# Waits in front of the prologue's quadratic row sums (`small_rows2`), which read the squared key and query planes

A Trainium2 kernel in raw Bass, reviewed for correctness before it was run.

## The reference

~~~python
import numpy as np
import jax
import jax.numpy as jnp
def _softmax(x, axis=-1):
    return jax.nn.softmax(x, axis=axis)
def _gelu(x):
    return jax.nn.gelu(x, approximate=True)
def _silu(x):
    return jax.nn.silu(x)
def _sigmoid(x):
    return jax.nn.sigmoid(x)
def _layernorm(x, axis=-1, eps=1e-05):
    m = jnp.mean(x, axis=axis, keepdims=True)
    v = jnp.var(x, axis=axis, keepdims=True)
    return (x - m) / jnp.sqrt(v + eps)
def _scatter_add(tgt, idx, src, axis=0):
    return tgt.at[idx].add(src)
def _segment_sum(src, seg, n):
    return jax.ops.segment_sum(src, seg, n)
kernel_name = 'mk_prb_d1_jaxref_r8_d39e0a'
def setup_inputs(seed: int=0):
    np.random.seed(seed)
    _w = jnp.asarray
    def _L0_attn_setup():
        import jax, jax.numpy as jnp
        import numpy as np
        NUM_BUCKETS = 63
        def _rp_bucket(N):
            rel = jnp.arange(N)[None, :] - jnp.arange(N)[:, None]
            half = NUM_BUCKETS // 2
            return (jnp.clip(rel, -half, half) + half).astype(jnp.int32)
        key = jax.random.key(seed)
        ks = jax.random.split(key, 7)
        B, N, C, H = (4, 128, 128, 16)
        hd = C // H
        g = lambda k, shp, sc: jax.random.normal(k, shp, jnp.float32) * sc
        return {'x': g(ks[0], (B, N, C), 1.0), 'w_qkv': g(ks[1], (3 * C, C), C ** (-0.5)), 'w_proj': g(ks[2], (C, C), C ** (-0.5)), 'b_proj': jnp.zeros((C,), jnp.float32), 'rpe_q_table': g(ks[3], (H, hd, NUM_BUCKETS), 0.02), 'rpe_k_table': g(ks[4], (H, hd, NUM_BUCKETS), 0.02), 'rpe_v_table': g(ks[5], (H, NUM_BUCKETS, hd), 0.02)}
    _L0_attn_in = _L0_attn_setup()
    def _L0_ffn_setup():
        import jax, jax.numpy as jnp
        import numpy as np
        E = 64
        K = 6
        CAP = 64
        ROUTE_SCALE = 1.0
        key = jax.random.key(seed)
        ks = jax.random.split(key, 9)
        B, S, D, I = (2, 128, 128, 88)
        SI = 2 * I
        s = 0.02
        return {'x': jax.random.normal(ks[0], (B, S, D), jnp.float32), 'gate_w': jax.random.normal(ks[1], (E, D), jnp.float32) * s, 'gate_b': jnp.zeros((E,), jnp.float32), 'w1': jax.random.normal(ks[2], (E, I, D), jnp.float32) * s, 'w2': jax.random.normal(ks[3], (E, D, I), jnp.float32) * s, 'w3': jax.random.normal(ks[4], (E, I, D), jnp.float32) * s, 'ws1': jax.random.normal(ks[5], (SI, D), jnp.float32) * s, 'ws2': jax.random.normal(ks[6], (D, SI), jnp.float32) * s, 'ws3': jax.random.normal(ks[7], (SI, D), jnp.float32) * s}
    _L0_ffn_in = _L0_ffn_setup()
    _d = {'L0_attn_x': _L0_attn_in['x'], 'L0_attn_w_qkv': _L0_attn_in['w_qkv'], 'L0_attn_w_proj': _L0_attn_in['w_proj'], 'L0_attn_b_proj': _L0_attn_in['b_proj'], 'L0_attn_rpe_q_table': _L0_attn_in['rpe_q_table'], 'L0_attn_rpe_k_table': _L0_attn_in['rpe_k_table'], 'L0_attn_rpe_v_table': _L0_attn_in['rpe_v_table'], 'L0_ffn_gate_w': _L0_ffn_in['gate_w'], 'L0_ffn_gate_b': _L0_ffn_in['gate_b'], 'L0_ffn_w1': _L0_ffn_in['w1'], 'L0_ffn_w2': _L0_ffn_in['w2'], 'L0_ffn_w3': _L0_ffn_in['w3'], 'L0_ffn_ws1': _L0_ffn_in['ws1'], 'L0_ffn_ws2': _L0_ffn_in['ws2'], 'L0_ffn_ws3': _L0_ffn_in['ws3']}
    _x0 = _d['L0_attn_x']
    _d['L0_attn_x'] = jax.random.normal(jax.random.fold_in(jax.random.key(seed), 1), (4, 1024, 128), dtype=_x0.dtype)
    del _x0
    return _d
def reference(L0_attn_x, L0_attn_w_qkv, L0_attn_w_proj, L0_attn_b_proj, L0_attn_rpe_q_table, L0_attn_rpe_k_table, L0_attn_rpe_v_table, L0_ffn_gate_w, L0_ffn_gate_b, L0_ffn_w1, L0_ffn_w2, L0_ffn_w3, L0_ffn_ws1, L0_ffn_ws2, L0_ffn_ws3):
    def _L0_attn_ref(x, w_qkv, w_proj, b_proj, rpe_q_table, rpe_k_table, rpe_v_table):
        import jax, jax.numpy as jnp
        import numpy as np
        NUM_BUCKETS = 63
        def _rp_bucket(N):
            rel = jnp.arange(N)[None, :] - jnp.arange(N)[:, None]
            half = NUM_BUCKETS // 2
            return (jnp.clip(rel, -half, half) + half).astype(jnp.int32)
        B, N, C = x.shape
        H = rpe_k_table.shape[0]
        hd = C // H
        scale = hd ** (-0.5)
        qkv = (x @ w_qkv.T).reshape(B, N, 3, H, hd).transpose(2, 0, 3, 1, 4)
        q, k, v = (qkv[0] * scale, qkv[1], qkv[2])
        attn = jnp.einsum('bhid,bhjd->bhij', q, k)
        rp = _rp_bucket(N)
        idx = rp[None, None]
        qL = jnp.einsum('bhid,hdm->bhim', q, rpe_k_table)
        attn = attn + jnp.take_along_axis(qL, idx, axis=-1)
        kL = jnp.einsum('bhjd,hdm->bhjm', k * scale, rpe_q_table)
        attn = attn + jnp.swapaxes(jnp.take_along_axis(kL, idx, axis=-1), 2, 3)
        attn = jax.nn.softmax(attn, axis=-1)
        out = jnp.einsum('bhij,bhjd->bhid', attn, v)
        a_t = attn.transpose(2, 3, 0, 1)
        S = jax.vmap(lambda a, seg: jax.ops.segment_sum(a, seg, num_segments=NUM_BUCKETS))(a_t, rp)
        out = out + jnp.einsum('inbh,hnd->bhid', S, rpe_v_table)
        x_out = out.transpose(0, 2, 1, 3).reshape(B, N, C)
        return x_out @ w_proj.T + b_proj
    def _L0_ffn_ref(x, gate_w, gate_b, w1, w2, w3, ws1, ws2, ws3):
        import jax, jax.numpy as jnp
        import numpy as np
        E = 64
        K = 6
        CAP = 64
        ROUTE_SCALE = 1.0
        shape = x.shape
        D = shape[-1]
        xf = x.reshape(-1, D)
        T = xf.shape[0]
        scores = jax.nn.softmax(xf @ gate_w.T, axis=-1)
        _, idx = jax.lax.top_k(scores + gate_b, K)
        weights = jnp.take_along_axis(scores, idx, axis=1) * ROUTE_SCALE
        flat_e = idx.reshape(-1)
        order = jnp.argsort(flat_e)
        se = flat_e[order]
        counts = jnp.bincount(flat_e, length=E)
        starts = jnp.cumsum(counts) - counts
        pos = jnp.arange(T * K) - starts[se]
        tok = order // K
        xb = jnp.zeros((E, CAP, D), xf.dtype).at[se, pos].set(xf[tok], mode='drop')
        h = jax.nn.silu(jnp.einsum('ecd,eid->eci', xb, w1)) * jnp.einsum('ecd,eid->eci', xb, w3)
        yb = jnp.einsum('eci,edi->ecd', h, w2)
        valid = (pos < CAP).astype(xf.dtype)
        contrib = yb[se, jnp.minimum(pos, CAP - 1)]
        wf = weights.reshape(-1)[order] * valid
        y = jnp.zeros_like(xf).at[tok].add(contrib * wf[:, None])
        z = jax.nn.silu(xf @ ws1.T) * (xf @ ws3.T) @ ws2.T
        return (y + z).reshape(shape)
    x = L0_attn_x
    xn = _layernorm(x, axis=-1)
    x = x + _L0_attn_ref(xn, L0_attn_w_qkv, L0_attn_w_proj, L0_attn_b_proj, L0_attn_rpe_q_table, L0_attn_rpe_k_table, L0_attn_rpe_v_table) + _L0_ffn_ref(xn, L0_ffn_gate_w, L0_ffn_gate_b, L0_ffn_w1, L0_ffn_w2, L0_ffn_w3, L0_ffn_ws1, L0_ffn_ws2, L0_ffn_ws3)
    return x
_drawn_inputs = setup_inputs
def setup_inputs(seed=0):
    import zlib
    import numpy as np
    out = dict(_drawn_inputs(seed))
    spreads = {'L0_attn_b_proj': (0.0, 0.367), 'L0_ffn_gate_b': (0.0, 0.8)}
    factors = {'L0_attn_rpe_q_table': 39.96,
     'L0_attn_rpe_k_table': 64.0,
     'L0_attn_rpe_v_table': 16.493,
     'L0_ffn_gate_w': 8.0,
     'L0_ffn_w1': 8.0,
     'L0_ffn_w2': 8.0,
     'L0_ffn_w3': 8.0,
     'L0_ffn_ws1': 8.0,
     'L0_ffn_ws2': 8.0,
     'L0_ffn_ws3': 8.0}
    for name, (base, spread) in spreads.items():
        noise = np.random.default_rng([zlib.crc32(name.encode()), seed]).standard_normal(out[name].shape)
        drawn = base * np.exp(spread * noise) if base else spread * noise
        out[name] = jnp.asarray(drawn.astype(out[name].dtype))
    for name, factor in factors.items():
        out[name] = (out[name] * factor).astype(out[name].dtype)
    return out
~~~

## The kernel before

This version failed with a data race:

~~~text
RaceCondition: Single-core race (core 0)
READ(ksq) without proper synchronization with prior op WRITE(ksq) which is Pool instruction #37, but this READ is only synchronized with Pool instructions through #34.
Prior Instruction I-28477 :  PL TensorTensor wait:S[p_hi]>=13 out=[dt.bfloat16@ksq_set+1024:[[2048, 128], [1, 512]]] in=[dt.bfloat16@plk0_set:[[1536, 128], [1, 512]], dt.bfloat16@plk0_set:[[1536, 128], [1, 512]]] op=AluOpType.mult  update:S[p_sq0]++1
Current Instruction I-248 :  PE Matmult out=[dt.float32@ps_set+263168:[[4096, 32], [1, 512]]] in=[dt.bfloat16@ksq_set+1024:[[2048, 128], [1, 512]], dt.bfloat16@cst_set+32:[[192, 128], [1, 32]]] start_tensor_calc=False stop_tensor_calc=True tile_size=(128, 32) tile_position=(0, 64)  update:S[p_pe]++1
~~~

Parts that the change does not touch are left out, as marked.

~~~python
import concourse.bass as bass
from concourse import mybir
from concourse.alu_op_type import AluOpType as ALU
from contextlib import ExitStack
F32 = mybir.dt.float32
BF16 = mybir.dt.bfloat16
F16 = mybir.dt.float16
U32 = mybir.dt.uint32
I32 = mybir.dt.int32
ACT = mybir.ActivationFunctionType
AX = mybir.AxisListType
SCALE = 8.0 ** -0.5
SHIFT = 64.0
SPAN = 134.0
WG = (5, 7, 8, 10, 12, 13, 15, 17, 18)
W0 = {3: (0, 1), 4: (2, 3), 5: (4, 5), 6: (6, 7, 8)}
EX = (4, 5, 7, 20, 22, 24, 27, 29)
SEL0, SELS = 8, 6
MO0, MOS, MOP = 184, 10, (2, 5, 7, 8, 10)
class Count:
    def __init__(self, sem):
        self.sem, self.v = sem, 0
# ... lines 23 to 50 left out
BITS = ("cst", "qc", "kc", "klc", "ekc", "cz")
KR = 108
ORDER = (0, 2, 4, 6, 1, 3, 5, 7)
LATE = (0, 2, 1, 3, 4, 6, 5, 7)
def build(nc, I, S, out):
    NH = 16
    I = {n: v.bitcast(BF16) if n in BITS else v for n, v in I.items()}
    RING, ACG = 8, 1
    CUTS = (256, 512, 768)
    root = ExitStack()
    with root:
        def sb(name, shape, dt, ctx=None):
            return (ctx or root).enter_context(nc.sbuf_tensor(name, shape, dt))
        def count(name):
            return Count(root.enter_context(nc.semaphore(name)))
        ps = root.enter_context(nc.psum_tensor("ps", [128, 8, 512], F32))
# ... lines 67 to 69 left out
        EKQ = [sb(f"EKQ{i}", [128, 2, 192], BF16) for i in range(2)]
        ident = sb("ident", [128, 128], F32)
        vr = sb("vr", [128, 32, 8], F32)
        RAB = [sb(f"RAB{i}", [128, 280], F32) for i in range(2)]
# ... lines 74 to 104 left out
        xnc = [sb(f"xnc{i}", [128, 4, 128], F32, pro) for i in range(2)]
        pl = [[sb(f"pl{w}{i}", [128, 3, 512], BF16, pro) for i in range(2)] for w in "kq"]
        rd = [[sb(f"rd{w}{i}", [128, 512], F32, pro)[:, :] for i in range(2)] for w in "kq"]
        tp = sb("tp", [128, 12, 512], BF16, pro)
        tm = sb("tm", [128, 12, 512], BF16, pro)
        prod = sb("prod", [128, 4, 512], BF16, pro)
        ksq = sb("ksq", [128, 4, 512], BF16, pro)
        qsq = sb("qsq", [128, 4, 512], BF16, pro)
        tr = [sb(f"tr{i}", [128, 512], F32, pro) for i in range(4)]
        vS = sb("vS", [128, 16, 32, 8], F32, pro)
# ... lines 115 to 132 left out
        cst = sb("cst", [128, 192], BF16, pro)
        fold = sb("fold", [128, 4, 32], F32, pro)
        kyr = sb("kyr", [128, 512], F32, pro)
        sm = sb("sm", [128, 64], F32, pro)
# ... lines 137 to 144 left out
        ws13 = wB[:, 529:913].rearrange("p (w c) -> p w c", w=3)
        ones2 = cst[:, 0:64].rearrange("p (a b) -> p a b", a=2)
        idb = cst[:, 64:192]
        RX = Sf[:, 0:386]
# ... lines 149 to 163 left out
        o_xn = [pcount(f"o_xn{i}") for i in range(2)]
        o_pl = [[pcount(f"o_pl{w}{i}") for i in range(2)] for w in "kq"]
        o_sc = [pcount(f"o_sc{i}") for i in range(2)]
        o_za = [pcount(f"o_za{i}") for i in range(2)]
# ... lines 168 to 171 left out
        for j in range(8):
# ... lines 173 to 176 left out
            if j == 1:
                WB = load(wB[:, :], I["wB"], ldB)
                load(ws2[:, :, :], I["ws2"], ldB)
                WB = load(cst[:, :], I["cst"], ldB)
# ... lines 181 to 209 left out
        def norm_x(j):
            i, c = j % 2, ORDER[j]
            for t in range(4):
                T = 4 * j + t
# ... lines 214 to 217 left out
        def transpose_x(j):
# ... lines 219 to 221 left out
            for t in range(4):
                m["tr", j] = PE.put(lambda e, t=t: e.transpose(ps[:, k, 128 * t:128 * t + 128], xnc[i][:, t], ident[:, :]), after=a, sig=s_tr)
                a = []
            m["xt", j] = AC.put(lambda e: e.activation(xnT[:, 512 * c:512 * c + 512], ps[:, k, :], ACT.Copy), after=[m["tr", j]], sig=s_xt)
            release(k, 1, m["xt", j])
        W2 = ((0, 1.0, ksq), (1, SCALE, qsq))
        def project(j):
            i, c = j % 2, ORDER[j]
            cs = slice(512 * c, 512 * c + 512)
            for w, sc_, sq in W2:
                k, free = take()
                m["pk", w, j] = k
                kq = PE.put(lambda e, w=w, k=k: e.matmul(ps[:, k, :], wkq[:, 128 * w:128 * w + 128], xnT[:, cs], start=True, stop=True), after=[WA, m["xt", j]] + free, sig=s_kq)
                m["hi", w] = AC.put(lambda e, w=w, k=k, sc_=sc_: e.activation(pl[w][i][:, 0, :], ps[:, k, :], ACT.Copy, scale=sc_),
                                    after=[kq, m.get(("opl", w, j - 2)), m.get(("prod", j - 2)), m.get(("sq", w, j - 2))], sig=s_hi)
                r1 = m["r1", w] = DVE.put(lambda e, w=w, k=k, sc_=sc_: e.scalar_tensor_tensor(rd[w][i], ps[:, k, :], sc_, pl[w][i][:, 0, :], ALU.mult, ALU.subtract),
                                          after=[m["hi", w], m.get(("lo", w, j - 2))], sig=s_r1)
                release(k, 1, r1)
        def project_parts(j):
# ... lines 241 to 243 left out
            old = [m.get(("rowsD", 0))] if j >= 4 else []
            for w, sc_, sq in W2:
                mid = AC.put(lambda e, w=w: e.activation(pl[w][i][:, 1, :], rd[w][i], ACT.Copy), after=[m["r1", w], m.get(("opl", w, j - 2))], sig=s_mid)
                lo = m["lo", w, j] = POOL.put(lambda e, w=w: e.tensor_tensor(pl[w][i][:, 2, :], rd[w][i], pl[w][i][:, 1, :], ALU.subtract), after=[mid, m.get(("opl", w, j - 2))], sig=s_lo)
                dst = S["kP" if w == 0 else "qP"][:, :, cs].rearrange("x p c -> p x c")
                m["opl", w, j] = SP.put(lambda e, w=w, dst=dst: e.dma_start(dst, pl[w][i][:, :, :]), after=[lo], sig=o_pl[w][i], n=16)
            for w, sc_, sq in W2:
                a, d, h_ = [m["hi", w]] + old, sq[:, b, :], pl[w][i][:, 0, :]
                if j < 7:
                    m["sq", w, j] = POOL.put(lambda e, d=d, h_=h_: e.tensor_tensor(d, h_, h_, ALU.mult), after=a, sig=s_sq[0])
                elif w == 0:
                    m["sq", w, j] = AC.put(lambda e, d=d, h_=h_: e.activation(d, h_, ACT.Square), after=a, sig=s_sq[1])
                else:
                    m["sq", w, j] = DVE.put(lambda e, d=d, h_=h_: e.tensor_tensor(d, h_, h_, ALU.mult), after=a, sig=s_sq[2])
        def project_prod(j):
            i, b = j % 2, ORDER[j] // 2
            old = [m.get(("rowsD", 0))] if j >= 4 else []
            m["prod", j] = DVE.put(lambda e: e.scalar_tensor_tensor(prod[:, b, :], pl[0][i][:, 0, :], rk31, pl[1][i][:, 0, :], ALU.add, ALU.mult), after=[m["hi", 0], m["hi", 1], WB] + old, sig=s_prod)
        def values(j):
            c = ORDER[j]
            for hb in range(2):
                k, free = take()
                for t in range(2):
                    T = 4 * c + 2 * hb + t
                    vg = PE.put(lambda e, t=t, T=T, k=k: e.matmul(ps[:, k, 192 * t:192 * t + 192], xnT[:, 128 * T:128 * T + 128], wvg, start=t == 0, stop=t == 1), after=[WA, m["xt", j]] + free, sig=s_vg)
                T = 4 * c + 2 * hb
                src = ps[:, k, 0:384].rearrange("p (t x) -> p t x", t=2)
# ... lines 271 to 273 left out
        def up(n):
# ... lines 275 to 278 left out
            for w in range(3):
                k, free = take()
                pk.append((k, PE.put(lambda e, k=k, w=w: e.matmul(ps[:, k, :], ws13[:, w, :], xnT[:, cs], start=True, stop=True), after=[WB, m["xt", j]] + free, sig=s_f1)))
            (ka, fa), (kb, fb), (kc, fc) = pk
            old = m.get(("fh", n - 1))
# ... lines 284 to 300 left out
                    r = 96 if hf else 128
                    m["z", n] = PE.put(lambda e, t=t, hf=hf, r=r: e.matmul(ps[:, k, 128 * t:128 * t + 128], fh[i][0:r, hf, 128 * t:128 * t + 128], ws2[0:r, hf, :], start=t == 0 and hf == 0, stop=t == 3 and hf == 1),
                                       after=[m["fh", n], WB] + free, sig=s_z)
            m["za", n] = DVE.put(lambda e: e.tensor_tensor(za[i][:, :, :].rearrange("p a b -> p (a b)"), ps[:, k, :], xs[:, j].rearrange("p a b -> p (a b)"), ALU.add),
                                 after=[m["z", n], m["xn", j], m.get(("oza", n - 2))], sig=s_za)
            release(k, 1, m["za", n])
            m["oza", n] = SP.put(lambda e: e.dma_start(S["acc"][512 * c:512 * c + 512, :].rearrange("(t p) d -> p t d", p=128), za[i][:, :, :]), after=[m["za", n]], sig=o_za[i], n=16)
        def rdve(fn, *after):
            return DVE.put(fn, after=after, sig=s_r)
        def router1(n):
            i, j = n % 2, LATE[n]
            a = rdve(lambda e: e.tensor_reduce(rmx[i][:, 0, :], lg[:, j], AX.X, ALU.max), m["lg", j], m.get(("rex", n - 2)))
            a = rdve(lambda e: e.tensor_scalar(rmx[i][:, 3, :], rmx[i][:, 0, :], -1.0, None, ALU.mult), a)
            for t in range(4):
                m["rex", n] = AC.put(lambda e, t=t: e.activation(sc[i][:, t, :], lg[:, j, t, :], ACT.Exp, bias=rmx[i][:, 3, t:t + 1]), after=[a, m.get(("osc", n - 2)), m.get(("rbi", n - 2))], sig=s_ra)
        def router2(n):
            i, c = n % 2, ORDER[LATE[n]]
            d = rdve(lambda e: e.tensor_reduce(rmx[i][:, 1, :], sc[i][:, :, :], AX.X, ALU.add), m["rex", n])
            d = rdve(lambda e: e.reciprocal(rmx[i][:, 2, :], rmx[i][:, 1, :]), d)
            for t in range(4):
                r = AC.put(lambda e, t=t: e.activation(sc[i][:, t, :], sc[i][:, t, :], ACT.Copy, scale=rmx[i][:, 2, t:t + 1]), after=[d], sig=s_ra)
            m["osc", n] = SP.put(lambda e: e.dma_start(S["xg"][512 * c:512 * c + 512, 128:192].rearrange("(t p) d -> p t d", p=128), sc[i][:, :, :]), after=[r], sig=o_sc[i], n=16)
            m["rbi", n] = POOL.put(lambda e: e.tensor_tensor(bi[i][:, :, :], sc[i][:, :, :], gateb.rearrange("p (o b) -> p o b", o=1).to_broadcast([128, 4, 64]), ALU.add),
                                   after=[r, WB, m.get(("rmk", n - 2))], sig=s_rp)
        def router3(n):
            i = n % 2
            for t in range(4):
                x = rdve(lambda e, t=t: e.max(v8[:, t, :], bi[i][:, t, :]), m["rbi", n], m.get("rmr"))
            x = rdve(lambda e: e.memset(v8[:, :, 6:8], 3e38), x)
            for t in range(4):
                m["rmr"] = rdve(lambda e, t=t: e.match_replace(rep[:, t, :], v8[:, t, :], bi[i][:, t, :], -3e38), x, m.get(("rmk", n - 1)))
            m["rmk", n] = rdve(lambda e: e.tensor_tensor(msk[n % 4][:, :, :], rep[:, :, :], bi[i][:, :, :], ALU.not_equal), m["rmr"], m.get(("rkt", n // 2 - 2)))
        def router4(n):
            k, free = take()
            d = 512 * ORDER[LATE[2 * n]]
            for x in range(2):
                for t in range(4):
                    m["rkt", n] = PE.put(lambda e, t=t, x=x: e.matmul(ps[64 * x:64 * x + 64, k, 128 * t:128 * t + 128], msk[(2 * n + x) % 4][:, t, :], idb, start=t == 0, stop=t == 3), after=[m["rmk", 2 * n + 1], WB] + free, sig=s_rpe)
            m["key"] = rdve(lambda e: e.scalar_tensor_tensor(keys[:, d:d + 512], kyr[:, :], float(-d), ps[:, k, :], ALU.add, ALU.mult), m["rkt", n], m["kyr"], m["rv"], m["rlen"])
            release(k, 1, m["key"])
        def fold_weights():
            a = dve(lambda e: e.tensor_scalar(bd, bd, SCALE, None, ALU.mult), WB)
            b = dve(lambda e: e.tensor_tensor(bd2[:, 0, :], bd[:, 0, :], bd[:, 1, :], ALU.subtract), a)
            b = dve(lambda e: e.tensor_tensor(bd2[:, 1, :], bd[:, 2, :], bd[:, 3, :], ALU.subtract), a)
            z = dve(lambda e: e.memset(fold[:, :, :], 0.0))
            yield
            k, free = take()
            for o, w, t in ((0, 0, bd[:, 0, :]), (16, 0, bd[:, 1, :]), (32, 1, bd[:, 2, :]), (48, 1, bd[:, 3, :]), (64, 1, bd2[:, 1, :]), (80, 0, bd2[:, 0, :]), (96, 1, bd[:, 4, :])):
                p = PE.put(lambda e, o=o, w=w, t=t: e.matmul(ps[:, k, o:o + 16], wn[:, w, :], t, start=o == 0, stop=o == 96), after=[WB, b] + free, sig=s_pe)
            yield
            m["fold"] = dve(lambda e: e.tensor_copy(fold[:, :, :].rearrange("p a b -> p (a b)")[:, 0:112], ps[:, k, 0:112]), p, z)
            release(k, 1, m["fold"])
        def near_tables():
            a = dve(lambda e: e.tensor_scalar(EKf[:, 0, :], RX[:, 0:192], RX[:, 384:385], SCALE, ALU.subtract, ALU.mult), RXm)
            a = dve(lambda e: e.tensor_scalar(EKf[:, 1, :], RX[:, 192:384], RX[:, 385:386], None, ALU.subtract), RXm)
            p3 = lambda p: EKp.rearrange("p (w x) c -> p w x c", w=2)[:, :, p, :]
            h = AC.put(lambda e: e.activation(p3(0), EKf, ACT.Copy), after=[a], sig=s_act)
            yield
            r = dve(lambda e: e.tensor_tensor(EKf, EKf, p3(0), ALU.subtract), h)
            h = AC.put(lambda e: e.activation(p3(1), EKf, ACT.Copy), after=[r], sig=s_act)
            yield
            m["ek"] = dve(lambda e: e.tensor_tensor(p3(2), EKf, p3(1), ALU.subtract), h)
            for s in range(3):
                for x in range(3):
                    p = (x + s) % 3
                    src = view(EKp[:, p, :], [[192 * (3 + x - p), 2], [1, 192]])
                    dst = S["EKQ"][24 * s + 8 * x:24 * s + 8 * x + 8].rearrange("d h c -> (d h) c")
                    m["oek"] = SP.put(lambda e, dst=dst, src=src: e.dma_start(dst.rearrange("p (a b) -> p a b", a=2), src), after=[m["ek"]], sig=o_ek, n=16)
        def lengths():
            t = dve(lambda e: e.tensor_tensor(rtab, rtab, rtab, ALU.mult), T16)
            t = dve(lambda e: e.tensor_reduce(sq16[:, :].rearrange("p (a b) -> p a b", a=2), rtab, AX.X, ALU.add), t)
            yield
            m["rlen"] = dve(lambda e: e.tensor_reduce(sm[0:16, 2:4], sq16[:, :].rearrange("p (a b) -> p a b", a=2), AX.X, ALU.max), t)
            t = dve(lambda e: e.tensor_tensor(wn[:, 2, :], wn[:, 2, :], wn[:, 2, :], ALU.mult), WB)
            m["wv"] = dve(lambda e: e.tensor_reduce(sm[:, 4:5], wn[:, 2, :], AX.X, ALU.max), t)
            yield
            t = dve(lambda e: e.memset(sm[:, 5:6], 0.0))
            t = dve(lambda e: e.tensor_tensor(rvt, rvt, rvt, ALU.mult), T16, t)
            m["rv"] = dve(lambda e: e.tensor_reduce(sm[0:16, 5:6], rvt, AX.X, ALU.max), t)
            m["sel"] = T16
        def rows(hf, lst, after):
            k, free = take()
            a = after + free
            for x, (lt, mov) in enumerate(lst):
                for b in range(4):
                    mv_ = mov(b)
                    r = PE.put(lambda e, b=b, lt=lt, mv_=mv_, x=x: e.matmul(ps[32 * b:32 * b + 32, k, :], lt, mv_, start=x == 0, stop=x == len(lst) - 1), after=a, sig=s_pe)
                    a = []
            return k, r
        def parts(lst):
            los = []
            hi = [AC.put(lambda e, k=k, o=o, c=c: e.activation(tp[:, o, :], ps[:, k, :], ACT.Copy, bias=-c if c else 0.0, scale=-1.0 if c else 1.0), after=[a, m.get("tpo")], sig=s_act) for k, o, a, c in lst]
            for x, (k, o, a, c) in enumerate(lst):
                R, P = tr[o // 3], ps[:, k, :]
                if c:
                    r1 = dve(lambda e, R=R, P=P, o=o, c=c: e.scalar_tensor_tensor(R[:, :], P, c, tp[:, o, :], ALU.add, ALU.add), hi[x], m.get(("tr", "r", o)))
                else:
                    r1 = dve(lambda e, R=R, P=P, o=o: e.tensor_tensor(R[:, :], P, tp[:, o, :], ALU.subtract), hi[x], m.get(("tr", "r", o)))
                if not c:
                    release(k, 1, r1)
                los.append(r1)
            mid = [AC.put(lambda e, o=o, c=c: e.activation(tp[:, o + 1, :], tr[o // 3][:, :], ACT.Copy, scale=-1.0 if c else 1.0), after=[r1], sig=s_act) for (k, o, a, c), r1 in zip(lst, los)]
            yield los
            for x, (k, o, a, c) in enumerate(lst):
                R = tr[o // 3]
                if c:
                    lo = dve(lambda e, R=R, o=o: e.scalar_tensor_tensor(tp[:, o + 2, :], R[:, :], -1.0, tp[:, o + 1, :], ALU.mult, ALU.subtract), mid[x])
                else:
                    lo = dve(lambda e, R=R, o=o: e.tensor_tensor(tp[:, o + 2, :], R[:, :], tp[:, o + 1, :], ALU.subtract), mid[x])
                m["tr", "r", o] = lo
                yield lo
        def out_rows(hf, t, tile, k, n, after):
            return SP.put(lambda e: e.dma_start(S["TT"][k:k + n, :, 512 * hf:512 * hf + 512].rearrange("k p c -> p k c"), tile[:, t:t + n, :]), after=after, sig=o_t[hf], n=16)
        def small_rows1(hf):
            X = lambda b: xnT[:, 1024 * b + 512 * hf:1024 * b + 512 * hf + 512]
            pre = [m["xt", 3 + 4 * hf], m["fold"], m["ek"]]
            lst = [rows(hf, [(fold[:, x, :], X)], pre) + (o,) for x, o in ((2, 6), (0, 3), (1, 9))]
            go = parts([(k, o, r, None) for k, r, o in lst])
            next(go)
            lo = next(go)
            for g in range(4):
                for p in range(3):
                    v = lambda t: t.rearrange("p (t g c) -> p t g c", g=4, c=32)[:, :, g, :]
                    cp = dve(lambda e, d=v(tm[:, 3 * g + p, :]), s_=v(tp[:, 6 + p, :]): e.tensor_copy(d, s_), lo, zm, m["oz"], m.get("tmo"))
            out_rows(hf, 0, tm, 6, 12, [cp])
            out_rows(hf, 3, tp, 3, 3, [next(go)])
            out_rows(hf, 9, tp, 18, 3, [next(go)])
        def small_rows2(hf):
            X = lambda b: xnT[:, 1024 * b + 512 * hf:1024 * b + 512 * hf + 512]
            J = 3 + 4 * hf
            k, r = rows(hf, [(fold[:, 3, :], X), (ones2[:, 0, :], lambda b: prod[:, b, :]), (ones2[:, 1, :], lambda b: ksq[:, b, :])], [m["xt", J], m["fold"], m["prod", J], m["sq", 0, J]])
            kq, rq = rows(hf, [(ones2[:, 0, :], lambda b: qsq[:, b, :])], [m["sq", 1, J]])
            m["rowsD", hf] = rq
            go = parts([(k, 0, r, SHIFT)])
            r1 = next(go)
            m["sf"] = AC.put(lambda e: e.activation(Sf[:, 512 * hf:512 * hf + 512], ps[:, k, :], ACT.Copy), after=r1 + [m["ek"]], sig=s_act)
            release(k, 1, m["sf"])
            m["nq"] = AC.put(lambda e: e.activation(nqf[:, 512 * hf:512 * hf + 512], ps[:, kq, :], ACT.Copy), after=[rq, m["oek"]], sig=s_act)
            release(kq, 1, m["nq"])
            out_rows(hf, 0, tp, 0, 3, [next(go)])
            m["k2", hf] = dve(lambda e: e.tensor_reduce(sm[:, hf:hf + 1], Sf[:, 512 * hf:512 * hf + 512], AX.X, ALU.max), m["sf"])
            m["tmo"] = m["tpo"] = (o_t[hf], o_t[hf].v)
        def check_span():
            a = dve(lambda e: e.tensor_tensor(sm[:, 0:1], sm[:, 0:1], sm[:, 1:2], ALU.max), m["k2", 0], m["k2", 1])
            o = dve(lambda e: e.memset(sm[0:1, 24:25], 1.0))
            k1, free = take()
            t = PE.put(lambda e: e.matmul(ps[0:1, k1, 0:128], sm[:, 0:1], ident[:, :], start=True, stop=True), after=[a] + free, sig=s_pe)
            t = dve(lambda e: e.tensor_reduce(sm[0:1, 8:24], ps[0:1, k1, 0:128].rearrange("p (b r) -> p r b", b=4)[:, 16:32, :], AX.X, ALU.max), t)
            release(k1, 1, t)
            yield
            k2, free = take()
            t = PE.put(lambda e: e.matmul(ps[0:16, k2, 0:1], sm[0:1, 8:24], sm[0:1, 24:25], start=True, stop=True), after=[t, o] + free, sig=s_pe)
            a1 = AC.put(lambda e: e.activation(sm[0:16, 32:33], ps[0:16, k2, 0:1], ACT.Sqrt, scale=1.008), after=[t], sig=s_act)
            release(k2, 1, a1)
            a2 = AC.put(lambda e: e.activation(sm[0:16, 33:35], sm[0:16, 2:4], ACT.Sqrt), after=[m["rlen"]], sig=s_act)
            nq = AC.put(lambda e: e.activation(nqf[:, :], nqf[:, :], ACT.Sqrt, scale=1.008), after=[m["nq"]], sig=s_act)
            t = dve(lambda e: e.tensor_tensor(sm[0:16, 36:37], sm[0:16, 32:33], sm[0:16, 33:34], ALU.add), a1, a2)
            t = dve(lambda e: e.scalar_tensor_tensor(sm[0:16, 37:38], sm[0:16, 32:33], SCALE, sm[0:16, 34:35], ALU.mult, ALU.mult), a1, a2, t)
            yield
            k3, free = take()
            t = PE.put(lambda e: e.matmul(ps[:, k3, 0:2], sel[:, :], sm[0:16, 36:38], start=True, stop=True), after=[t, m["sel"]] + free, sig=s_pe)
            t = dve(lambda e: e.tensor_copy(sm[:, 38:40], ps[:, k3, 0:2]), t)
            release(k3, 1, t)
            t = dve(lambda e: e.scalar_tensor_tensor(nqf[:, :], nqf[:, :], sm[:, 38:39], Sf[:, :], ALU.mult, ALU.subtract), nq, t, m["sf"])
            t = dve(lambda e: e.tensor_reduce(sm[:, 40:41], nqf[:, :], AX.X, ALU.max), t)
            t = dve(lambda e: e.scalar_tensor_tensor(sm[:, 41:42], sm[:, 40:41], -SPAN, sm[:, 39:40], ALU.add, ALU.add), t)
            t = dve(lambda e: e.tensor_scalar(sm[:, 42:43], sm[:, 4:5], -1e4, None, ALU.add), t, m["wv"])
            t = dve(lambda e: e.tensor_scalar(sm[:, 43:44], sm[:, 5:6], -1e8, None, ALU.add), t, m["rv"])
            t = dve(lambda e: e.tensor_reduce(sm[:, 44:45], sm[:, 41:44], AX.X, ALU.max), t)
            yield
            k4, free = take()
            t = PE.put(lambda e: e.matmul(ps[0:1, k4, 0:128], sm[:, 44:45], ident[:, :], start=True, stop=True), after=[t] + free, sig=s_pe)
            t = dve(lambda e: e.tensor_reduce(sm[0:1, 45:46], ps[0:1, k4, 0:128], AX.X, ALU.max), t)
            release(k4, 1, t)
            t = dve(lambda e: e.tensor_scalar(sm[0:1, 46:47], sm[0:1, 45:46], 0.0, None, ALU.is_le), t)
            m["flag"] = dve(lambda e: e.tensor_copy(flag[0:1, 0:1], sm[0:1, 46:47]), t)
        def head_loads(lane, h, i, st, free, C, czero=False):
            for x0, x1, o in ((0, 3, 0), (1, 3, 24), (0, 1, 40), (2, 3, 48), (0, 2, 56)):
                lane.put(lambda e, x0=x0, x1=x1, o=o: e.dma_start(q[i][o:o + 8 * (x1 - x0), 32:4128], S["qP"][x0:x1, h:128:16, :].rearrange("x d c -> (x d) c")), after=free, sig=C["q"], n=16)
            for s in range(3):
                lane.put(lambda e, s=s: e.dma_start(kU[i][24 * s:24 * s + 24, :], S["kP"][:, h:128:16, :].rearrange("x d c -> (x d) c")), after=free, sig=C["k"], n=16)
            q3 = q[i][:, 32:4128].rearrange("p (b c) -> p b c", b=4)
            if czero:
                lane.put(lambda e: e.dma_start(q3[72:75], I["cz"].rearrange("p (b c) -> p b c", b=4)), after=free, sig=C["q"], n=16)
                lane.put(lambda e: e.dma_start(q3[75:78], S["TT"][3:6, h:128:32, :]), after=free, sig=C["q"], n=16)
            else:
                lane.put(lambda e: e.dma_start(q3[72:78], S["TT"][0:6, h:128:32, :]), after=free, sig=C["q"], n=16)
            st["q", h] = lane.put(lambda e: e.dma_start(q3[78:93], S["TT"][3:18, 16 + h:128:32, :]), after=free, sig=C["q"], n=16)
            st["k", h] = lane.put(lambda e: e.dma_start(kU[i][93:108, :].rearrange("p (b c) -> p b c", b=4), S["TT"][6:21, h:128:32, :]), after=free, sig=C["k"], n=16)
            st["t", h] = lane.put(lambda e: e.dma_start(EKQ[i][0:72, :, :].rearrange("p a b -> p (a b)"), S["EKQ"][:, h, :]), after=free, sig=C["t"], n=16)
        def kl_load(lane, h, i, half, st, free, c):
            v = lambda t, r0, r1: t[r0:r1, :].rearrange("p (b c) -> p b c", b=4)[:, :, 512 * half:512 * half + 512]
            lane.put(lambda e: e.dma_start(v(kL, 0, 72), v(kU[i], 0, 72)), after=free + [st["k", h]], sig=c, n=16)
            st["L", h, half] = lane.put(lambda e: e.dma_start(v(kL, 105, 108), S["TT"][18:21, 16 + h:128:32, 512 * half:512 * half + 512]), after=free, sig=c, n=16)
        def two(k):
            return ps[:, k:k + 2, :].rearrange("p a b -> p (a b)")
        def w_job(lane, P, i, bb, kind, after, sig, l0=0, l1=32):
            a = after
            for l in range(l0, l1):
                o = 32 * bb + l
                lt = kU[i][0:KR, l:4096:32] if kind == 0 else q[i][0:KR, o:o + 4065:32]
                tab = EKQ[i][0:KR, kind, 64 * bb + 31 - l:64 * bb + 63 - l]
                r = lane.put(lambda e, l=l, lt=lt, tab=tab: e.matmul(P[:, 32 * (l - l0):32 * (l - l0) + 32], lt, tab, start=True, stop=True), after=a, sig=sig if l == l1 - 1 else None)
                a = []
            return r
        def w_out(P, bb, kind, l0=0, l1=32):
            if kind == 0:
                dst, src = W96[:, :, 32 * bb + l0:32 * bb + l1], P.rearrange("p (j i) -> p i j", i=32)[:, l0:l1, :]
            else:
                dst, src = WQ[:, :, l0:l1], P.rearrange("p (i j) -> p i j", j=32)
            return lambda e: e.transpose(dst.rearrange("p a b -> p b a"), src)
        def w_sum(bb):
            d = W96[:, :, 32 * bb:32 * bb + 32]
            return lambda e: e.tensor_tensor(d, d, WQ, ALU.add)
        def w_move(W, x, b, g, t0, t1):
            return lambda e: e.dma_start(W[32 * g:32 * g + 32, x:x + t1 - t0, b, 32 * g:32 * g + 96], W96[32 * b:32 * b + 32, g + 4 * t0:4 * t1:4, :])
        def scores(lane, k, i, t, b, hf, after, sig):
            c, a = 128 * t + 64, after
            lo, hi = 512 * hf, 512 * hf + 512
            pieces = [(u, x, y) for u, x, y in ((0, lo, min(c, hi)), (1, max(c, lo), hi)) if x < y]
            for n, (u, x, y) in enumerate(pieces):
                lt = (kL if u else kU[i])[0:KR, 1024 * b + 128 * t:1024 * b + 128 * t + 128]
                r = lane.put(lambda e, lt=lt, x=x, y=y: e.matmul(ps[:, k, x - lo:y - lo], lt, q[i][0:KR, 32 + 1024 * b + x:32 + 1024 * b + y], start=True, stop=True),
                             after=a, sig=sig if n == len(pieces) - 1 else None)
                a = []
            return r
        def window(k, W, x, t, b, hf):
            lo = max(128 * t - 32, 512 * hf, 0)
            hi = min(128 * t + 160, 512 * hf + 512, 1024)
            if lo >= hi:
                return None
            win = ps[:, k, lo - 512 * hf:hi - 512 * hf]
            w = W[:, x, b, lo - 128 * t + 32:hi - 128 * t + 32]
            return lambda e: e.tensor_tensor(win, win, w, ALU.add)
        lC = [{n: count(f"ld_{n}{i}") for n in "qktvr"} for i in range(2)]
        lL = [count(f"ld_L{i}") for i in range(2)]
        wmv = [count(f"wmv{i}") for i in range(8)]
        c_qk, c_add, c_exp, c_pv, c_wg, c_wt, c_cp, c_t1, c_t2, c_ps, c_pt, c_nat, c_vp, c_rw, c_nrm, c_rec, c_xo, c_wa, c_cpa, c_ini = [
            count("a_" + n) for n in "qk add exp pv wg wt cp t1 t2 ps pt nat vp rw nrm rec xo wa cpa ini".split()]
        for j in range(2):
            stats_a(j)
            stats_b(j)
            norm_x(j)
        transpose_x(0)
        stats_a(2)
        load(q[0][93:108, 32:4128], I["qc"], ldK)
        load(kU[0][72:93, :], I["kc"], ldK)
        for i in range(2):
            load(EKQ[i][72:108, :, :], I["ekc"], ldK)
        m["cc"] = load(kL[72:105, :], I["klc"], ldK)
        st = {}
        st["r", 0] = load(RAB[0][:, :], I["rab"][:, 0], lC[0]["r"])
        dmk = POOL.put(lambda e: e.iota(dmp[:, :], [[0, 1]], base=0, channel_multiplier=1, allow_small_or_imprecise_dtypes=True), sig=s_pool)
        POOL.put(lambda e: e.memset(q[0][:, 0:32], 0.0), sig=s_pool)
        m["pad"] = POOL.put(lambda e: e.memset(q[0][:, 4128:4160], 0.0), sig=s_pool)
        weights = [f() for f in (fold_weights, near_tables, lengths)]
        for j in range(8):
            project(j)
            if j + 1 < 8:
                transpose_x(j + 1)
            if j + 2 < 8:
                stats_b(j + 2)
# ... lines 563 to 581 left out
        WW = sb("WW", [128, 4096], F32)
        T1o = sb("T1o", [128, 32 * 64 + 32], F32)
        V = [sb("V0", [128, 3, 32, 18], F32), None]
# ... lines 585 to 590 left out
        RW = [sb(f"RW{i}", [128, 4, 32], F32) for i in range(2)]
        Nat = sb("Nat", [128, 16, 32], F32)
        PT = sb("PT", [128, 3, 34, 8], F32)
# ... lines 594 to 596 left out
        WQ = WW[:, 3072:4096].rearrange("p (a b) -> p a b", b=32)
# ... lines 598 to 602 left out
        WJ = [(bb, kind, x) for bb in range(3) for kind, x in ((0, 0), (1, 0), (1, 1))]
# ... lines 604 to 674 left out
        PRO = [(c, c.v) for c in allcounts if c.v]
        BAR = PRO + [(c, c.v) for c in [c_wg, c_wt, c_wa, c_ini, c_vp] + wmv + lL + [x for d in lC for x in d.values()] if c.v]
# ... lines 677 to 681 left out
        GW = Pw[:, :, :, :, :].rearrange("p i b t c -> p (i b t c)").rearrange("p (t b c) -> p t b c", t=8, b=4)
        MX = ring[:, 0:4, :]
        MR = ring[:, 4:8, :]
# ... lines 685 to 692 left out
        for h in range(16):
# ... lines 694 to 707 left out
            for n in range(64):
# ... lines 709 to 715 left out
                M, P = MX[:, b, 512 * hf:512 * hf + 512], ps[:, k, :]
# ... lines 717 to 740 left out
        c_gat, c_w13, c_w2, c_mt, c_mx, c_mf, c_mu, c_mg, c_mh, c_m2, c_me, c_my, c_ms, c_sc, c_sel, c_selp, c_seld = [
            count("m_" + n) for n in "gat w13 w2 tr xt f1 tanh g h tr2 ht y ys sct sel selp seld".split()]
        def load_consts():
            load(q[1][93:108, 32:4128], I["qc"], lC[1]["q"])
# ... lines 745 to 795 left out
        QS = (0,) + CUTS + (1024,)
        KQ = (2, 3, 0, 1)
# ... lines 798 to 836 left out
        CH = ((0,), (0, 1), (1,))
        def pside(h, bb, ch):
# ... lines 839 to 844 left out
            P = ps[:, kb, 0:256]
# ... lines 846 to 863 left out
        def norm(h):
            a = [st["nat", h]]
            for bb in (1, 0, 2):
                o = 2 - bb
                P = PT[:, bb, o:o + 32, :].rearrange("p (a b) d -> p a b d", a=2)
# ... lines 869 to 951 left out
        G = 8 * NH
# ... lines 953 to 966 left out
        SEL = [lambda r=r, f=f: f(r) for r in range(8) for f in (sel_round, sel_drop)][:15] + [sel_join] + [lambda r=r: sel_last(r) for r in range(8)] + [lambda: (sel_turn(), sel_index()), lambda: (m_load(0), m_load2(0))]
# ... lines 968 to 1002 left out
        for n in range(4 * G + 72):
# ... lines 1004 to 1018 left out
            if n < 4 * G:
                qk(h, t, b)
            kq = (b - 1) % 4
            gp = g - 1 if b >= 1 else g - 2
            if 0 <= gp < G:
                pvpart(*divmod(gp, 8), kq)
            if n < 4 * G:
                post(h, t, b)
# ... lines 1027 to 1038 left out
        XT_ = [ring[:, 2 * k, :] for k in range(2)]
# ... lines 1040 to 1046 left out
        for y in range(4):
            k, free = take(2)
            P = two(k)
            for z in range(8):
                f_ = PE.put(lambda e, y=y, z=z, P=P: e.transpose(P[:, 128 * z:128 * z + 128], XoF[:, 8 * y + z, :], ident[:, :]), after=[lx, xf] + free, sig=c_ft)
            X = XT_[y % 2]
# ... lines 1053 to 1055 left out
            P = two(k)
# ... lines 1057 to 1088 left out
SCRATCH = {"qP": ([3, 128, 4096], BF16), "kP": ([3, 128, 4096], BF16), "TT": ([21, 128, 1024], BF16), "EKQ": ([72, 16, 384], BF16), "v": ([16, 128, 256], F32),
           "xg": ([4160, 192], F32), "acc": ([4160, 128], F32), "xo": ([128, 32, 128], F32)}
def layout(inp):
    import numpy as np
    one = np.uint16(0x3F80)
    A = {k.split("_", 2)[2]: np.asarray(v) for k, v in inp.items()}
    f32 = np.float32
    D = {}
    w = A["w_qkv"]
    perm = np.arange(128).reshape(16, 8).T.reshape(-1)
    D["x"] = A["x"].reshape(4096, 128)
    rq, rk, rv = A["rpe_q_table"], A["rpe_k_table"], A["rpe_v_table"]
    def pad(a, n, ax):
        s = list(a.shape)
# ... lines 1103 to 1106 left out
    for h in range(16):
        for c, (t, n) in enumerate(((rk, 62), (rk, 0), (rq, 0), (rq, 62), (rq, 31))):
            bd[h, :, c, h] = t[h, :, n]
    w1, w3, w2 = A["ws1"].T, A["ws3"].T, A["ws2"].T
# ... lines 1111 to 1115 left out
    RX = np.zeros((8, 16, 2, 3, 64), f32)
    for bb in range(3):
        RX[:, :, 0, bb] = rq[:, :, np.clip(32 * (bb - 1) + xs - 31, -31, 31) + 31].transpose(1, 0, 2)
        RX[:, :, 1, bb] = rk[:, :, np.clip(32 * (1 - bb) + xs - 31, -31, 31) + 31].transpose(1, 0, 2)
    D["RX"] = np.concatenate([RX.reshape(128, 384), rq[:, :, 0].T.reshape(128, 1), rk[:, :, 62].T.reshape(128, 1)], 1)
    s16 = np.zeros((16, 4, 32), f32)
    for h in range(16):
        s16[h, :, h] = 1
    D["t16"] = np.concatenate([np.stack([rk.transpose(0, 2, 1), rq.transpose(0, 2, 1)], 1).reshape(16, 1008), rv.reshape(16, 504)], 1)
    D["sel16"] = s16.reshape(16, 128)
    RA, RB = np.zeros((2, 4, 32, 16, 4, 4, 8), f32)
    VL = (set(), {1, 3}, {0, 1, 2, 3})
# ... lines 1128 to 1159 left out
def program(nc, D, **kw):
    I = {n: nc.dram_tensor(f"in_{n}_dram", list(v.shape), mybir.dt.from_np(v.dtype), kind="ExternalInput").ap() for n, v in D.items()}
    S = {n: nc.dram_tensor(f"s_{n}", shape, dt, kind="Internal").ap() for n, (shape, dt) in SCRATCH.items()}
    out = nc.dram_tensor("out_0_dram", [4096, 128], F32, kind="ExternalOutput").ap()
    build(nc, I, S, out, **kw)
def kernel(**inputs):
    import concourse.bacc as _bacc
    from concourse.bass_utils import run_bass_kernel_spmd as _run
    D = layout(inputs)
# ... lines 1169 to 1173 left out
~~~

## The change

`small_rows2` sums `prod`, `ksq` and `qsq` within each head, over its channels, with matmuls against the `ones2` columns, four 512-column blocks for each half of the sequence. The squares come from the Pool engine for chunks 0 to 6, and from the Scalar and Vector engines for chunk 7, each with its own semaphore. The change makes the first matmul of each group wait for the squares of chunk `J - 1` as well as chunk `J`, so that the second half is ordered behind both the last Pool square and the chunk-7 square.

~~~diff
--- before.py
+++ after.py
@@ -427,10 +427,10 @@
             out_rows(hf, 9, tp, 18, 3, [next(go)])
         def small_rows2(hf):
             X = lambda b: xnT[:, 1024 * b + 512 * hf:1024 * b + 512 * hf + 512]
             J = 3 + 4 * hf
-            k, r = rows(hf, [(fold[:, 3, :], X), (ones2[:, 0, :], lambda b: prod[:, b, :]), (ones2[:, 1, :], lambda b: ksq[:, b, :])], [m["xt", J], m["fold"], m["prod", J], m["sq", 0, J]])
-            kq, rq = rows(hf, [(ones2[:, 0, :], lambda b: qsq[:, b, :])], [m["sq", 1, J]])
+            k, r = rows(hf, [(fold[:, 3, :], X), (ones2[:, 0, :], lambda b: prod[:, b, :]), (ones2[:, 1, :], lambda b: ksq[:, b, :])], [m["xt", J], m["fold"], m["prod", J], m["sq", 0, J - 1], m["sq", 0, J]])
+            kq, rq = rows(hf, [(ones2[:, 0, :], lambda b: qsq[:, b, :])], [m["sq", 1, J - 1], m["sq", 1, J]])
             m["rowsD", hf] = rq
             go = parts([(k, 0, r, SHIFT)])
             r1 = next(go)
             m["sf"] = AC.put(lambda e: e.activation(Sf[:, 512 * hf:512 * hf + 512], ps[:, k, :], ACT.Copy), after=r1 + [m["ek"]], sig=s_act)
~~~

## The check

The check is the build for the chip, then a run in the instruction-level simulator with its race detector on. The run must end, and the outputs must be finite and agree with the reference within bounds. The ways it can end:

A. it passes
B. a data race: two accesses to the same memory (SBUF, PSUM or DRAM) that nothing orders, a PSUM bank conflict among them
C. a semaphore race: a wait that different increments can meet, or an increment or clear that is not ordered with a wait and can change what the wait sees
D. deadlock or hang: instructions wait on each other for ever, whether the build finds the cycle, the simulator stops, or the run times out
E. NaN or inf turns up in an output or on the way
F. wrong values: finite, but they differ from the reference by more than the check allows
G. a read of memory that was never written or still holds another tile's data, or an access out of bounds
H. the build refuses the kernel: no space, an operand or instruction that the hardware rules do not allow, or a check of the builder such as low-precision accumulation
I. the chip stops the program with an error

## The review, before the run

**The reported race.** `b = ORDER[j] // 2` gives b = 0,1,2,3 for j = 0..3 and again for j = 4..7. The detector names `ksq` at element 1024, which is b = 2. The writer waits for `p_hi >= 13`, and with two `hi` increments per chunk that is j = 6, w = 0. So the reader is `small_rows2(1)`, J = 7. The old wait `m["sq", 0, 7]` is a Scalar-engine event on `s_sq[1]` and says nothing about Pool's square of chunk 6.

**ksq, second half.**
- b = 2: `m["sq", 0, J - 1]` is now the Pool event of j = 6, the 13th increment of `s_sq[0]`.
- b = 0 and 1 (j = 4, 5): earlier Pool instructions, covered by the same wait.
- b = 3: `m["sq", 0, 7]`, Scalar.
- The waits sit on the first matmul of `rows` (`a = after + free`, then `a = []`). The other matmuls follow in PE order.

**qsq, second half.** Before the change it had the same hole, because chunk 7's w = 1 square is on the Vector engine (`s_sq[2]`). `m["sq", 1, 6]` is Pool's 14th square and covers b = 0..2. `m["sq", 1, 7]` covers b = 3.

**First half.** J = 3 and J - 1 = 2 are both Pool events on `s_sq[0]`. The extra wait is redundant and harmless.

**prod.** All eight are Vector instructions on `s_prod`, so waiting for J covers the earlier ones. The old run had already passed these reads (x = 1) before it stopped at x = 2.

**Overwriting between halves.** Squares and products with j >= 4 wait for `rowsD` of half 0. That is the last `qsq` matmul, issued after all `ksq` and `prod` reads of that half. It also orders the Scalar and Vector writes of b = 3 behind Pool's j = 3 writes, because that row group waited for them.

**pl reuse.** `hi(j)` waits for `opl`, `prod` and `sq` of j - 2. The reads in `r1` and `mid` lie behind `lo` and then `opl`. The highest `sq` asked for is j = 5, still Pool.

**Semaphore counts.** The three `s_sq` counters each have one engine as incrementer. Pool gives 2 per chunk for j = 0..6, 14 in all; Scalar and Vector give 1 each. No two engines can meet the same wait.

**Deadlock.** Both new keys are set by `project_parts(J - 1)`, emitted before the rows of J. Pool's square of j = 6 waits only for `hi` and `rowsD` 0, both emitted earlier. If the lanes keep emission order, every wait points backwards and no cycle forms.

**PSUM.** Each b writes its own 32-partition quadrant of one bank, with `start` at x = 0. That clears only that bank and quadrant, as the Trainium skill's PSUM page states. `r1` (Vector) and `sf` (Scalar) read the bank one after the other, and the release comes after `sf`.

**Downstream.** `tp` is rewritten after `tpo`, the full total of `o_t`. `tr` is rewritten after `lo`, which waited for `mid`. `check_span` chains `sm`, `nqf` and `Sf` through `k2`, `nq` and `sf`. The operands and arithmetic of the matmuls do not change.

**Least trust.** The old run stopped at about PE instruction 248, so nearly the whole main part was not exercised in that run, and much of it is not shown. With chunk 7's squares off Pool, PE no longer learns of Pool's `lo(7)` through `sq`. A later reuse of `rd` or `pl` memory relies on the `P0` list, which takes every counter in `allcounts` raised by then. The stores of `pl` wait for `lo` themselves. Nothing visible depends on the lost ordering.

Chances: A 0.75, B 0.13, C 0.02, D 0.02, E 0.01, F 0.04, G 0.01, H 0.01, I 0.01.

Forecast: A

## The result

The version passed the check.

## Why

**The tool text fixes which square was loose.** The prior write waits for `S[p_hi]>=13` and goes to `ksq_set+1024`. `project` raises `s_hi` twice per chunk, so 13 is the key plane of j = 6. `ORDER[6] // 2` is 2, and 2 × 512 = 1024. The reader has `tile_position=(0, 64)`, which is b = 2 in `rows`, and `start_tensor_calc=False stop_tensor_calc=True`, which is the last list entry, `ksq`. So the read belongs to `small_rows2(1)`, where J = 7.

**Why the old wait missed it.** For j = 7 and w = 0 the square runs on the Scalar engine and signals `s_sq[1]`. That event carries no news of Pool's square of j = 6.

It does carry older news. `m["hi", w]` of chunk 7 waits for `m.get(("sq", w, j - 2))`, the Pool squares of j = 5. This fits the text "only synchronized with Pool instructions through #34": if no other Pool work falls between, #35 and #36 are the two `lo` of j = 6 and #37 is its key square. It also explains why b = 0 and b = 1 were not reported and b = 2 was.

**What orders it now.** The added `m["sq", 0, J - 1]` is the 13th increment of `s_sq[0]`. Pool alone raises that counter, once per square. Pool raises it 14 times in all and takes its instructions in order, so a value of 13 means that the first thirteen squares are complete, among them those of j = 4 and j = 5. `m["sq", 0, J]` still covers b = 3.

**The twin in `qsq`.** Chunk 7's query square is on the Vector engine (`s_sq[2]`), and Pool's square of j = 6 is increment 14, one past what the key wait gives. The second edited line supplies `m["sq", 1, J - 1]`. Editing only the `ksq` line would have left the same hole one matmul group later, unless a line left out orders it (not run). Replacing `J` by `J - 1`, instead of adding it, would have dropped the explicit wait for the chunk-7 square in b = 3 (not run).

**Write after read.** Squares of j >= 4 overwrite slots that half 0 read. They wait for `m.get(("rowsD", 0))`, the last `qsq` matmul of half 0, which follows that half's `ksq` matmuls in PE order.

**No new cycle.** Pool's squares of j = 6 wait for that chunk's `hi` and for `rowsD` 0. Neither depends on the rows of J = 7. In half 0 both J and J - 1 are Pool events, so the extra wait is redundant there.

**Values.** The edit adds waits only. Operands, `start` and `stop` flags and PSUM banks are as before.

**What decides and what stays open.** The earlier run failed at this read, and the passing version differs only in these two wait lists, so the pair pins the cure for `ksq`. It does not separate the two edits: no run shows the `qsq` wait left out. The pass also covers the main part, but its orderings cannot be explained line by line where the code is left out.

## On a chip

No chip run is shown. The cure rests on completion counts of a semaphore that only Pool raises, so by the code it does not depend on engine speeds. One point that stays open is numerical: the ScalarE page of the Trainium skill gives `exp` and `sqrt` loose table budgets, and the router's `Exp` and the `Sqrt` steps of `check_span` rely on them.

## The review in hindsight

The forecast was right. The deciding step was reading `p_hi >= 13` as "j = 6, w = 0" and then seeing that the old wait, a Scalar event on `s_sq[1]`, "says nothing about Pool's square of chunk 6". It also checked `qsq` for the same hole instead of stopping at the named buffer, and found that the second edited line closes it.

Two points were brief. "earlier Pool instructions, covered by the same wait" is right but leaves its reason unsaid: one counter is raised once per Pool square, and Pool takes its instructions in order, so 13 stands for the first thirteen of the fourteen. And "the old run stopped at about PE instruction 248" takes `I-248` for a position on the PE, which the tool text does not settle. It gives `I-28477` for Pool's #37, so on Pool at least these labels are not per-engine counts.

The review also left "only synchronized with Pool instructions through #34" unexplained. The wait of `hi` on the square of j - 2 fits it, if no other Pool work falls between, and would have shown why b = 0 and b = 1 escaped the report.

## What to carry to other kernels

When the last trip of a loop moves a write to another engine, a reader that waits only for that last trip can lose sight of the earlier trips' engine. Ask for one event per writing engine: the last one each of them gives for the data that is read. After repairing the buffer a race report names, check every sibling buffer built by the same loop, because a report such as the one here names a single race. Decode the semaphore value in the report into a trip and an operand before judging a fix.
